# A change to a kernel

A Trainium2 kernel in raw Bass. Each change is traced through the code before it is run; then its result is given, and at the end why.

## The inputs

From the reference program:

~~~python
kernel_name = 'mk_macaron_d1_jaxref_r8_d4f7f5'
_drawn_inputs = setup_inputs
def setup_inputs(seed: int=0):
    np.random.seed(seed)
    _w = jnp.asarray
    def _L0_attn_setup():
        import jax, jax.numpy as jnp
        import numpy as np
        import math
        N_HEADS = 16
        def _rope_cache(seq_len, head_dim, dtype):
            half = head_dim // 2
            inv_freq = 1.0 / 10000.0 ** (jnp.arange(half, dtype=jnp.float32) / half)
            t = jnp.arange(seq_len, dtype=jnp.float32)
            freqs = jnp.einsum('t,f->tf', t, inv_freq)
            cos = jnp.repeat(jnp.cos(freqs), 2, axis=-1).astype(dtype)
            sin = jnp.repeat(jnp.sin(freqs), 2, axis=-1).astype(dtype)
            return (cos, sin)
        def _rotate_half(x):
            x1 = x[..., ::2]
            x2 = x[..., 1::2]
            return jnp.stack((-x2, x1), axis=-1).reshape(x.shape)
        key = jax.random.key(seed)
        ks = jax.random.split(key, 5)
        B, T, D = (2, 256, 256)
        s = 1.0 / math.sqrt(D)
        return {'x': jax.random.normal(ks[0], (B, T, D), dtype=jnp.float32), 'Wq': jax.random.normal(ks[1], (D, D), dtype=jnp.float32) * s, 'Wk': jax.random.normal(ks[2], (D, D), dtype=jnp.float32) * s, 'Wv': jax.random.normal(ks[3], (D, D), dtype=jnp.float32) * s, 'Wo': jax.random.normal(ks[4], (D, D), dtype=jnp.float32) * s}
    _L0_attn_in = _L0_attn_setup()
    def _L0_ffn_setup():
        import jax, jax.numpy as jnp
        import numpy as np
        HIDDEN = 256
        INTER = 704
        B, S = (2, 256)
        def _ternary(key, shape):
            return jax.random.randint(key, shape, -1, 2).astype(jnp.float32)
        key = jax.random.key(seed)
        ks = jax.random.split(key, 7)
        x = jax.random.normal(ks[0], (B, S, HIDDEN), dtype=jnp.float32)
        gate_w = _ternary(ks[1], (INTER, HIDDEN))
        up_w = _ternary(ks[2], (INTER, HIDDEN))
        down_w = _ternary(ks[3], (HIDDEN, INTER))
        gate_s = jax.random.uniform(ks[4], (INTER,), minval=0.01, maxval=0.1, dtype=jnp.float32)
        up_s = jax.random.uniform(ks[5], (INTER,), minval=0.01, maxval=0.1, dtype=jnp.float32)
        down_s = jax.random.uniform(ks[6], (HIDDEN,), minval=0.01, maxval=0.1, dtype=jnp.float32)
        return {'x': x, 'gate_w': gate_w, 'up_w': up_w, 'down_w': down_w, 'gate_s': gate_s, 'up_s': up_s, 'down_s': down_s}
    _L0_ffn_in = _L0_ffn_setup()
    _d = {'L0_attn_x': _L0_attn_in['x'], 'L0_attn_Wq': _L0_attn_in['Wq'], 'L0_attn_Wk': _L0_attn_in['Wk'], 'L0_attn_Wv': _L0_attn_in['Wv'], 'L0_attn_Wo': _L0_attn_in['Wo'], 'L0_ffn_gate_w': _L0_ffn_in['gate_w'], 'L0_ffn_up_w': _L0_ffn_in['up_w'], 'L0_ffn_down_w': _L0_ffn_in['down_w'], 'L0_ffn_gate_s': _L0_ffn_in['gate_s'], 'L0_ffn_up_s': _L0_ffn_in['up_s'], 'L0_ffn_down_s': _L0_ffn_in['down_s']}
    _x0 = _d['L0_attn_x']
    _d['L0_attn_x'] = jax.random.normal(jax.random.fold_in(jax.random.key(seed), 1), (4, 1024, 256), dtype=_x0.dtype)
    del _x0
    return _d
def setup_inputs(seed=0):
    import zlib
    import numpy as np
    out = dict(_drawn_inputs(seed))
    spreads = {}
    factors = {}
    for name, (base, spread) in spreads.items():
        noise = np.random.default_rng([zlib.crc32(name.encode()), seed]).standard_normal(out[name].shape)
        drawn = base * np.exp(spread * noise) if base else spread * noise
        out[name] = jnp.asarray(drawn.astype(out[name].dtype))
    for name, factor in factors.items():
        out[name] = (out[name] * factor).astype(out[name].dtype)
    return out
~~~

## The kernel

This version passes the check below. Parts that the changes do not touch are left out, as marked.

~~~python
from contextlib import ExitStack
import numpy as np
import concourse.bass as bass
from concourse import mybir
from concourse.alu_op_type import AluOpType as ALU
F32 = mybir.dt.float32
F32R = mybir.dt.float32r
BF16 = mybir.dt.bfloat16
ACT = mybir.ActivationFunctionType
AX = mybir.AxisListType.X
P = 128
B, T, D = 4, 1024, 256
H, HD = 16, 16
INTER = 704
NT = B * T // P
BT = T // P
NI = 6
GUW = 2 * INTER
NG = 4
LAG = 1
# ... lines 21 to 31 left out
    def wait(self, *toks):
        for tok in toks:
            if tok is None:
                continue
            sem, val = tok
            if self.seen.get(sem, 0) < val:
                self.seen[sem] = val
                self.ops.append((None, sem, val))
    def do(self, fn, sem=None, by=1, general=False):
        self.ops.append((fn, sem, by) if not general else (fn, sem, by, True))
        if sem is not None:
            sem.n += by
            return (sem, sem.n)
        return None
    def mark(self):
        return len(self.ops)
# ... lines 48 to 58 left out
class Ring:
    def __init__(self, bufs):
        self.bufs = bufs
        self.free = [[] for _ in bufs]
        self.at = -1
    def take(self):
        self.at = (self.at + 1) % len(self.bufs)
        return self.at, self.bufs[self.at], self.free[self.at]
def macaron(nc, x_in, wgu, wd, wqkv, wo, gsc, usc, dsc, ident_in, cos_in, sin_in, strip_in, out):
    ctx = ExitStack()
    with ctx:
        mem_base = 16512
        cursor = [mem_base]
        def place(name, shape, dt=F32, at=None):
            size = int(np.prod(shape[1:])) * (2 if dt == BF16 else 4)
            off = cursor[0] if at is None else at
            t = nc.alloc_sbuf_tensor_at(name, list(shape), dt, offset=off)
            if at is None:
                cursor[0] = (off + size + 31) // 32 * 32
                assert cursor[0] <= 229344, (name, cursor[0])
            return t
        sems = {}
        def sem(name):
            if name not in sems:
                sems[name] = Sem(ctx.enter_context(nc.semaphore(name)))
            return sems[name]
        PE, DVE, ACTE, POOL, SP = Queue(), Queue(), Queue(), Queue(), Queue()
        tn, ve, sc, gp = nc.tensor, nc.vector, nc.scalar, nc.gpsimd
        psum = ctx.enter_context(nc.psum_tensor("psum", [P, 8, 512], F32))
        X = place("X", [P, NT, D])
        IDT = place("IDT", [P, P])
# ... lines 90 to 92 left out
        DS = place("DS", [P, D])
        GS = place("GS", [P, NI])
        US = place("US", [P, NI])
# ... lines 96 to 98 left out
        FS = place("FS", [1, 1])
        FLAG = place("FLAG", [1, 2], mybir.dt.int32)
        WQH = place("WQH", [P, 2, 768], F32R)
# ... lines 102 to 108 stand in the diff
            toks = [(s, s.n) for s in sems.values() if s.n]
            for q in (PE, DVE, ACTE, POOL, SP):
                q.wait(*toks)
        def load(name, dst, src):
            return SP.do(lambda: nc.sync.dma_start(dst, src), sem(name), 16)
# ... lines 114 to 117 left out
        def banks(*ids):
            r = Ring([psum[:, i, :] for i in ids])
            r.free = [psfree[i] for i in ids]
            return r
        def release(free, *toks):
            free[:] = [t for t in toks if t is not None]
        def layernorm_stats(tiles, ST, MV, VE, RS, free, tag):
            n = len(tiles)
            DVE.wait(*free)
            for i, t in enumerate(tiles):
                DVE.wait(xtok[t])
                a = DVE.do(lambda i=i, t=t: ve.bn_stats(ST[:, i, :], X[:, t, :]), sem("dve_bn" + tag))
            DVE.wait(a)
            for i in range(n):
                a = DVE.do(lambda i=i: ve.bn_aggr(MV[:, i, :], ST[:, i, :]), sem("dve_bn" + tag))
            DVE.wait(a)
            v = DVE.do(lambda: ve.tensor_scalar(VE[:, 0:n], MV[:, 0:n, 1], EPS, None, ALU.add), sem("dve_var" + tag))
            POOL.wait(v, nh_tok)
            return POOL.do(lambda: gp.tensor_tensor(RS[:, 0:n], VE[:, 0:n], NH[:, 0:n], ALU.pow), sem("pool_rstd" + tag))
        def normalise(i, t, XN, MV, RS, rstd, tag):
            DVE.wait(rstd)
            return DVE.do(lambda: ve.tensor_scalar(XN[:, i, :], X[:, t, :], MV[:, i, 0:1], RS[:, i:i + 1],
# ... lines 140 to 151 stand in the diff
            d = DVE.do(lambda: ve.tensor_scalar(FL[:, 2:4], FL[:, 0:2], 0.0, None, ALU.not_equal), sem("dve_flag"))
            PE.wait(d, nh_tok)
            bank, free = psum[:, 6, :], psfree[6]
            PE.wait(*free)
            t = PE.do(lambda: tn.matmul(bank[0:1, 0:2], ONE[:, 0:1], FL[:, 2:4], start=True, stop=True), sem("pe_flag"))
            DVE.wait(t)
            d = DVE.do(lambda: ve.tensor_reduce(out=FS[0:1, 0:1], in_=bank[0:1, 0:2], axis=AX, op=ALU.add), sem("dve_flag"))
            release(free, d)
            DVE.wait(d)
# ... lines 161 to 228 stand in the diff
            hl_tok, hh_tok = {}, {}
            st_free = []
            xn_tok = {}
            rstd = {}
            def ln_stats(c):
# ... lines 234 to 246 stand in the diff
                        PE.wait(xn_tok[c, i])
                        tok = PE.do(lambda kt=kt, i=i, bank=bank: tn.transpose(
# ... lines 249 to 267 stand in the diff
                return tok
            def gate_up(c, i):
                _, gb, gfree = gu.take()
                gt = up_matmuls(c, 2 * P * i, gb, gfree)
                if i < 5:
                    _, ub, ufree = gu.take()
                    ut = up_matmuls(c, 2 * P * i + P, ub, ufree)
                    gp_, up_ = slice(0, P), slice(0, P)
                else:
                    ub, ut = gb, gt
# ... lines 278 to 297 stand in the diff
                if i == 5:
                    gu_tok[c] = ut
            def down(c, pr):
                _, bank, free = dn.take()
                PE.wait(*free)
                for tt in range(2):
# ... lines 304 to 311 stand in the diff
                                start=(n == 0), stop=(n == 17)), sem("pe_dn" + tag) if last else None,
                                general=w is WDL)
# ... lines 314 to 320 stand in the diff
                release(free, d)
                t = 4 * c + 2 * pr
                POOL.wait(d, xn_tok[c, 3])
                a = POOL.do(lambda: gp.tensor_tensor(X[:, t:t + 2, :], X[:, t:t + 2, :], t2[:, :, :], ALU.add),
                            sem("pool_x" + tag))
                release(tfree, a)
                xtok[t] = xtok[t + 1] = a
# ... lines 328 to 410 stand in the diff
            np_free, nm_free = {0: [], 1: []}, {0: [], 1: []}
            nm_dma = {}
            def qkv_steps(b, pr):
                t0 = BT * b + 2 * pr
                tiles = [t0, t0 + 1]
                s = {}
                def stats():
                    s["rstd"] = layernorm_stats(tiles, ST, MV, VE, RS, st_free, "_a")
# ... lines 419 to 428 stand in the diff
                    PE.wait(*free)
                    tok = product(bank, i, 0, 512, k, hi, lo, WQH, WQL, wq_tok)
                    t = 2 * pr + i
                    DVE.wait(tok, tab, *t1_free)
# ... lines 433 to 439 stand in the diff
                    for g in range(NG):
                        POOL.wait(*r_read.get(NG * b + g - 6, []))
                    POOL.wait(d)
# ... lines 443 to 449 stand in the diff
                                dst[:, :, :, e0], v1[:, :, :, e0], v2[:, :, :, e1], ALU.add), sem("pool_r"))
                    release(t1_free, r)
                    r_tok[b, pr] = r
                def val():
                    k, hi, lo, lfree = s["lh"]
                    _, bank, free = misc.take()
                    PE.wait(*free)
# ... lines 457 to 463 stand in the diff
                    release(free, v_tok[b])
                return [stats, norm, turn, lambda: qk(0), lambda: qk(1), val]
            def lhs_parts(src, ready, done):
                _, bank, free = misc.take()
                k, _, lfree = lh.take()
                PE.wait(ready, *free)
# ... lines 470 to 477 left out
                ACTE.wait(tok, *lfree)
                hi = ACTE.do(lambda: sc.activation(LH[k][:, :, :, :], b4, ACT.Copy), sem("act_lh"))
# ... lines 480 to 484 left out
            def product(dst, i, col, n, k, hi, lo, wh, wl, wtok):
                m = 0
                PE.wait(*wtok)
                for kt in range(2):
                    for x, w, need in ((LH, wh, hi), (LL, wh, lo), (LH, wl, hi)):
                        PE.wait(need)
                        tok = PE.do(lambda kt=kt, x=x, w=w, m=m: tn.matmul(
                            dst, x[k][:, kt, i, :], w[:, kt, col:col + n], start=(m == 0), stop=(m == 5)),
                            sem("pe_proj") if m == 5 else None)
                        m += 1
                return tok
            def stack_steps(gr, half):
                b, g = divmod(gr, NG)
                s = {}
                GH, GL, g_read = GH2[half], GL2[half], g_free[half]
                def turn():
                    _, bank, free = misc.take()
                    PE.wait(r_tok[b, 2 * half], r_tok[b, 2 * half + 1], *free)
                    for i in range(4):
                        src = R[gr % 6][:, 4 * half + i, :, :].rearrange("p a n -> p (a n)")
                        tok = PE.do(lambda i=i, src=src: tn.transpose(bank[:, i * P:(i + 1) * P], src, IDT[:, :]),
                                    sem("pe_zT") if i == 3 else None)
                    r_read.setdefault(gr, []).append(tok)
                    ACTE.wait(tok, *g_read)
                    hi = ACTE.do(lambda: sc.activation(GH[:, :], bank, ACT.Copy), sem("act_gh"))
                    DVE.wait(hi, *g_read)
                    lo = DVE.do(lambda: ve.tensor_tensor(GL[:, :], bank, f32(GH[:, :]), ALU.subtract), sem("dve_gl"))
                    release(free, lo)
                    s["parts"] = hi, lo
                def move():
# ... lines 515 to 517 left out
                    for slot, (qs, ks) in enumerate(((GH, GH), (GH, GL), (GL, GH))):
                        for p in range(2):
                            o = 32 * slot
                            todo.append((q[o:o + 32, p, n], qs[32 * p:32 * p + 32, :]))
                            for hh in range(2):
                                i, o = 64 + 32 * p + 16 * hh, 32 * slot + 16 * hh
                                todo.append((k[o:o + 16, p, hh, n], ks[i:i + 16, :]))
# ... lines 525 to 531 stand in the diff
                    release(g_read, *toks)
                    qk_tok[gr, half] = toks
                return [turn, move]
            g_free = [[], []]
            def max_steps(gr):
                q, k = Q[gr % 2], K[gr % 2]
                np_, nm = NP[gr % 2], NM[gr % 2]
                def score(t, ch, h):
                    c2 = t // 4
                    p, hh = divmod(h, 2)
                    n = 512 if ch < c2 else (t % 4 + 1) * P
                    nn = max(n, 256)
                    _, bank, free = sm.take()
                    PE.wait(*qk_tok[gr, ch], *qk_tok[gr, c2], *free)
# ... lines 546 to 553 left out
                    else:
                        DVE.wait(tab)
# ... lines 556 to 605 left out
            def units(gr):
                return [(gr, c2, j) for c2 in range(2) for j in range(4 * c2 + 4)]
            def expo_steps(u):
# ... lines 609 to 616 left out
                def head(h):
                    p, hh = divmod(h, 2)
                    _, bank, free = st.take()
                    PE.wait(nm_dma[gr, c2], *qk_tok[gr, c2], *qk_tok[gr, j // 4], *free)
                    tok = PE.do(lambda: tn.matmul(
                        bank[:, base:512], kk[0:100, p, hh, j * P:(j + 1) * P],
                        q[0:100, p, 512 * c2 + base:512 * c2 + 512], start=True, stop=True), sem("pe_st"))
                    ACTE.wait(tok, *pt_free[k])
# ... lines 625 to 627 left out
                    if h == 3:
# ... lines 629 to 632 left out
                        if d >= 0:
                            POOL.wait(e)
# ... lines 635 to 640 left out
            def weigh(done):
                (gr, c2, j), k, skip, n, e = done
                b, g = divmod(gr, NG)
                if j == 0:
                    _, bank, free = ob.take()
# ... lines 646 to 652 stand in the diff
                    v = V[b % 2][:, j, col:col + 32]
                    tok = PE.do(lambda h=h, v=v: tn.matmul(
# ... lines 655 to 658 left out
                if last:
                    ACTE.wait(tok, *os_free)
                    o_tok[gr, c2] = ACTE.do(lambda: sc.activation(OS[:, :], bank, ACT.Copy), sem("act_o"))
                    release(free, o_tok[gr, c2])
            os_free, rc_free = [], []
            o_tok = {}
            def divide(gr, c2):
                b, g = divmod(gr, NG)
                _, bank, free = misc.take()
                PE.wait(o_tok[gr, c2], *free)
# ... lines 669 to 674 left out
                r = DVE.do(lambda: ve.reciprocal(RC[:, :], v[:, :, 16]), sem("dve_rc"))
                DVE.wait(r, *on_free[b % 2])
# ... lines 677 to 688 left out
                def turn():
                    dst = []
                    s["lh"] = lhs_parts(lambda i, kt: ON[b % 2][:, t + i, kt * P:(kt + 1) * P], on_tok[b], dst)
                    release(on_free[b % 2], *dst)
# ... lines 693 to 709 left out
            def spread(steps, a, z):
                return [(a + (z - a) * (i + 0.5) / len(steps), f) for i, f in enumerate(steps)]
            def spread_by(steps, a, z):
                whole, at, plan = sum(n for n, _ in steps), 0, []
                for n, f in steps:
                    plan.append((a + (z - a) * (at + n / 2) / whole, f))
                    at += n
                return plan
            late = {}
            def timetable(gr):
                b, g = divmod(gr, NG)
                plan = [(0.55, lambda: divide(gr, 0))]
# ... lines 722 to 729 left out
                if gr + 2 < 4 * NG:
                    turn, move = stack_steps(gr + 2, 0)
                    turn1, move1 = stack_steps(gr + 2, 1)
                    plan += [(0.62, turn), (0.73, move), (0.93, turn1)]
# ... lines 734 to 790 stand in the diff
        def _(eng):
            SP.play(eng)
        @block.gpsimd
        def _(eng):
            POOL.play(eng)
        @block.scalar
        def _(eng):
            ACTE.play(eng)
        @block.vector
        def _(eng):
            DVE.play(eng)
        @block.tensor
        def _(eng):
# ... lines 804 to 813 left out
def rope_tables():
    half = HD // 2
# ... lines 816 to 827 left out
    gt, ut = a["ffn_gate_w"].T, a["ffn_up_w"].T
# ... lines 829 to 833 left out
    wd = np.zeros((NI * P, D), np.float32)
# ... lines 835 to 837 left out
    us = np.zeros((P, NI), np.float32)
# ... lines 839 to 867 left out
~~~

## The check

Each version is built for the chip and then run in the instruction-level simulator with its race detector on. The run must end, and the outputs must be finite and agree with the reference within bounds. A version can fail by a data race, a semaphore race, a deadlock, NaN or inf, wrong values, a read of memory that it has not written, or a refusal by the build. The simulator fills memory that was never written with NaN and refuses most reads of bytes that still belong to an earlier tile.

## Change 1, to the kernel above

~~~diff
--- before.py
+++ after.py
@@ -102,7 +102,48 @@
         WQL = place("WQL", [P, 2, 768], F32R)
         WOH = place("WOH", [P, 2, D], F32R)
         WOL = place("WOL", [P, 2, D], F32R)
-        region = cursor[0]
+        raw1 = cursor[0]
+        R = [place(f"R{i}", [P, BT, 2, 64]) for i in range(4)]
+        V = [place("V0", [P, BT, 288])]
+        XNA = place("XNa", [P, 2, D])
+        LH = [place("LH", [P, 2, 2, P], F32R)]
+        LL = [place("LL", [P, 2, 2, P], F32R)]
+        rot = cursor[0]
+        T1 = place("T1", [P, 32, HD])
+        T2A = place("T2a", [P, 32, HD])
+        rest1 = cursor[0]
+        R += [place(f"R{i}", [P, BT, 2, 64]) for i in range(4, 6)]
+        qk0 = cursor[0]
+        Q = [place("Q0", [P, 2, T], F32R)]
+        K = [place("K0", [P, 2, 2, T], F32R)]
+        q1 = cursor[0]
+        Q += [place("Q1", [P, 2, T], F32R)]
+        vk1 = cursor[0]
+        V += [place("V1", [P, BT, 288])]
+        K += [place("K1", [P, 2, 2, T], F32R)]
+        gsplit = cursor[0]
+        GH2 = [place(f"GH{i}", [P, 512], F32R) for i in range(2)]
+        GL2 = [place(f"GL{i}", [P, 512], F32R) for i in range(2)]
+        pt0 = cursor[0]
+        ONR = place("ONR", [2, 2 * T], F32R, at=pt0)
+        PT = [place(f"PT{i}", [P, 4, 512]) for i in range(3)]
+        on0 = cursor[0]
+        ON = [place(f"ON{i}", [P, BT, D]) for i in range(2)]
+        os0 = cursor[0]
+        OS = place("OS", [P, 512])
+        NMT = Ring([place("NMT", [8, 512], F32R)])
+        NP_AT = cursor[0]
+        NP = [place(f"NP{i}", [P, 2, 8, 4]) for i in range(2)]
+        NM = [place(f"NM{i}", [P, 2, 4, 4, 2], F32R) for i in range(2)]
+        RC = place("RC", [P, 16])
+        ST = place("STa", [P, 2, 6])
+        MV = place("MVa", [P, 2, 2])
+        VE = place("VEa", [P, 2])
+        RS = place("RSa", [P, 2])
+        STF = place("STf", [P, 4, 6])
+        MVF = place("MVf", [P, 4, 2])
+        VEF = place("VEf", [P, 4])
+        RSF = place("RSf", [P, 4])
         def f32(ap):
             return ap.bitcast(F32)
         def barrier():
@@ -140,12 +181,12 @@
                                                    ALU.subtract, ALU.mult), sem("dve_xn" + tag))
         POOL.do(lambda: gp.memset(ONE[:, :], 1.0), sem("pool_const"))
         nh_tok = POOL.do(lambda: gp.memset(NH[:, :], -0.5), sem("pool_const"))
-        marks, flag_tok = [], []
+        marks, flag_tok, raw_read, over = [], [], [], {}
         def weights_flag(WGL, WDL, wgl_tok, wdl_tok):
-            DVE.wait(wgl_tok)
+            DVE.wait(*wgl_tok)
             DVE.do(lambda: ve.tensor_reduce(out=FL[:, 0:1], in_=f32(WGL[:, :, :]), axis=mybir.AxisListType.XY, op=ALU.max,
                                             apply_absolute_value=True), sem("dve_flag"))
-            DVE.wait(wdl_tok)
+            DVE.wait(*wdl_tok)
             d = DVE.do(lambda: ve.tensor_reduce(out=FL[:, 1:2], in_=f32(WDL[:, :, :]), axis=mybir.AxisListType.XY,
                                                 op=ALU.max, apply_absolute_value=True), sem("dve_flag"))
             DVE.wait(d)
@@ -161,68 +202,101 @@
             d = DVE.do(lambda: ve.tensor_copy(FLAG[0:1, 0:1], FS[0:1, 0:1]), sem("dve_flag"))
             flag_tok.append(d)
         def ffn(ph):
-            cursor[0] = region
             tag = f"_f{ph}"
-            WGH = place("WGH" + tag, [P, 2, GUW], F32R)
-            WGL = place("WGL" + tag, [P, 2, GUW], F32R)
-            WDH = place("WDH" + tag, [P, NI, D], F32R)
-            WDL = place("WDL" + tag, [P, NI, D], F32R)
-            XN = place("XNf" + tag, [P, 4, D])
-            XH = [place(f"XHf{i}" + tag, [P, 2, 512], F32R) for i in range(2)]
-            XL = [place(f"XLf{i}" + tag, [P, 2, 512], F32R) for i in range(2)]
-            G = Ring([place(f"G{i}" + tag, [P, 512]) for i in range(2)])
-            HF = Ring([place(f"HF{i}" + tag, [P, 512]) for i in range(2)])
-            HH = [place(f"HH{i}" + tag, [P, NI, 512], F32R) for i in range(2)]
-            HL = [place(f"HL{i}" + tag, [P, NI, 512], F32R) for i in range(2)]
-            T2 = Ring([place(f"T2{i}" + tag, [P, 2, D]) for i in range(2)])
-            ST = place("STf" + tag, [P, 4, 6])
-            MV = place("MVf" + tag, [P, 4, 2])
-            VE = place("VEf" + tag, [P, 4])
-            RS = place("RSf" + tag, [P, 4])
-            RG = place("RG" + tag, [P, 2, GUW])
-            RD = place("RD" + tag, [P, NI, D])
-            if ph == 1:
-                RQ = place("RQ" + tag, [P, 2, 768])
-                RO = place("RO" + tag, [P, 2, D])
-            xt = banks(0, 1)
-            gu = banks(2, 3, 4, 5)
-            dn = banks(6, 7)
-            if ph == 1:
+            here = [None]
+            def lay(name, shape, dt=F32, at=None):
+                if at is not None:
+                    here[0] = at
+                size = int(np.prod(shape[1:])) * 4
+                t = place(name + tag, shape, dt, at=here[0])
+                here[0] += size
+                return t
+            first = ph == 1
+            RG = lay("RG", [P, 2, GUW], at=raw1)
+            if first:
+                RD = lay("RD", [P, NI, D])
+                RQ = lay("RQ", [P, 2, 768])
+                RO = lay("RO", [P, 2, D])
+                assert here[0] <= rot
+                WGH = lay("WGH", [P, 2, GUW], F32R, at=rest1)
+                WGL = lay("WGL", [P, 2, GUW], F32R)
+                WDH = lay("WDH", [P, NI, D], F32R)
+            else:
+                WGH = lay("WGH", [P, 2, GUW], F32R)
+                RD = lay("RD", [P, NI, D], at=rest1)
+                WGL = lay("WGL", [P, 2, GUW], F32R, at=qk0)
+                WDH = lay("WDH", [P, NI, D], F32R)
+            WDL = lay("WDL", [P, NI, D], F32R)
+            XN = lay("XN", [P, 4, D], at=None if first else rot)
+            XH, XL, HH, HL = [], [], [], []
+            for i in range(2):
+                XH.append(lay(f"XH{i}", [P, 2, 512], F32R, at=None if first else (on0, gsplit)[i]))
+                XL.append(lay(f"XL{i}", [P, 2, 512], F32R))
+            G = [lay(f"G{i}", [P, 512], at=None if first or i else q1) for i in range(2)]
+            HF = [lay(f"HF{i}", [P, 512]) for i in range(2)]
+            for i in range(2):
+                HH.append(lay(f"HH{i}", [P, NI, 512], F32R, at=None if first else (pt0, vk1)[i]))
+                HL.append(lay(f"HL{i}", [P, NI, 512], F32R))
+            T2 = [lay(f"T2{i}", [P, 2, D], at=None if first or i else os0) for i in range(2)]
+            if first:
+                assert here[0] <= NP_AT
+            G, HF, T2 = Ring(G), Ring(HF), Ring(T2)
+            ST, MV, VE, RS = STF, MVF, VEF, RSF
+            xt = banks(5, 6)
+            gu = banks(1, 2, 3, 4)
+            dn = banks(0, 7)
+            need = (lambda name: []) if first else (lambda name: over[name]())
+            wg_cols = [(0, 384), (384, 768), (768, 1152), (1152, GUW)]
+            wd_rows = [(0, 3), (3, NI)]
+            tk = {"id": None, "sc": None, "ds": None}
+            rg_tok, rd_tok, wgh_tok, wgl_tok, wdh_tok, wdl_tok = {}, {}, {}, {}, {}, {}
+            def load_gate_up():
+                src = wgu.rearrange("(k p) n -> p k n", p=P)
+                SP.wait(*need("RG"))
+                for i, (a, z) in enumerate(wg_cols):
+                    rg_tok[i] = load(f"dma_rg{i}" + tag, RG[:, :, a:z], src[:, :, a:z])
+            def load_down():
+                src = wd.rearrange("(k p) n -> p k n", p=P)
+                SP.wait(*need("RD"))
+                for i, (a, z) in enumerate(wd_rows):
+                    rd_tok[i] = load(f"dma_rd{i}" + tag, RD[:, a:z, :], src[:, a:z, :])
+            def loads():
                 def load_x(c):
                     tok = load(f"dma_x{c}", X[:, 4 * c:4 * c + 4, :], xsrc[:, 4 * c:4 * c + 4, :])
                     for t in range(4 * c, 4 * c + 4):
                         xtok[t] = tok
                 load_x(0)
-                id_tok = load("dma_id", IDT[:, :], ident_in)
-            else:
-                id_tok = None
-            rg_tok = load("dma_rg", RG[:, :, :], wgu.rearrange("(k p) n -> p k n", p=P))
-            if ph == 1:
+                tk["id"] = ACTE.do(lambda: nc.scalar.dma_start(IDT[:, :], ident_in), sem("dma_id"), 16)
+                load_gate_up()
                 load("dma_sc", GS[:, :], gsc)
-                sc_tok = load("dma_sc", US[:, :], usc)
+                tk["sc"] = load("dma_sc", US[:, :], usc)
                 load_x(1)
-            else:
-                sc_tok = None
-            rd_tok = load("dma_rd", RD[:, :, :], wd.rearrange("(k p) n -> p k n", p=P))
-            if ph == 1:
-                ds_tok = load("dma_ds", DS[:, :], dsc.unsqueeze(0).broadcast_to([P, D]))
+                load_down()
+                tk["ds"] = load("dma_ds", DS[:, :], dsc.unsqueeze(0).broadcast_to([P, D]))
                 for c in range(2, 8):
                     load_x(c)
-                rq_tok = load("dma_rq", RQ[:, :, :], wqkv.rearrange("(k p) n -> p k n", p=P))
-                ro_tok = load("dma_ro", RO[:, :, :], wo.rearrange("(k p) n -> p k n", p=P))
+                tk["rq"] = load("dma_rq", RQ[:, :, :], wqkv.rearrange("(k p) n -> p k n", p=P))
+                tk["ro"] = load("dma_ro", RO[:, :, :], wo.rearrange("(k p) n -> p k n", p=P))
                 load("dma_tab", COS[:, :, :], cos_in)
                 load("dma_tab", SIN[:, :, :], sin_in)
                 load("dma_tab", STRIP[:, :], strip_in)
-            else:
-                ds_tok = None
             def split(dst_h, dst_l, raw, tok, name):
-                DVE.wait(tok)
+                DVE.wait(tok, *need("QK0"))
                 h = DVE.do(lambda: ve.tensor_copy(dst_h, raw), sem("dve_wh" + name))
-                POOL.wait(h)
+                POOL.wait(h, *need("QK0"))
                 return h, POOL.do(lambda: gp.tensor_tensor(dst_l, raw, f32(dst_h), ALU.subtract), sem("pool_wl" + name))
-            for i in range(2):
-                DVE.do(lambda i=i: ve.memset(f32(HH[i][0:64, 5, :]), 0.0), sem("dve_hz" + tag))
-                hz = DVE.do(lambda i=i: ve.memset(f32(HL[i][0:64, 5, :]), 0.0), sem("dve_hz" + tag))
+            def split_gate_up(i):
+                c = slice(*wg_cols[i])
+                wgh_tok[i], wgl_tok[i] = split(WGH[:, :, c], WGL[:, :, c], RG[:, :, c], rg_tok[i], tag)
+            def split_down(i):
+                c = slice(*wd_rows[i])
+                wdh_tok[i], wdl_tok[i] = split(WDH[:, c, :], WDL[:, c, :], RD[:, c, :], rd_tok[i], tag)
+            hz = {}
+            def clear():
+                for i in range(2):
+                    DVE.wait(*need(f"HH{i}"))
+                    DVE.do(lambda i=i: ve.memset(f32(HH[i][0:64, 5, :]), 0.0), sem("dve_hz" + tag))
+                    hz[i] = DVE.do(lambda i=i: ve.memset(f32(HL[i][0:64, 5, :]), 0.0), sem("dve_hz" + tag))
             pe_xT = {}
             xh_tok, xl_tok = {}, {}
             gu_tok, dn_tok = {}, {}
@@ -234,13 +308,13 @@
                 rstd[c] = layernorm_stats(range(4 * c, 4 * c + 4), ST, MV, VE, RS, st_free, tag)
             def ln_norm(c, i):
                 if i == 0:
-                    DVE.wait(pe_xT.get((c - 1, 1)))
+                    DVE.wait(pe_xT.get((c - 1, 1)), *need("XN"))
                 xn_tok[c, i] = normalise(i, 4 * c + i, XN, MV, RS, rstd[c], tag)
                 if i == 3:
                     release(st_free, xn_tok[c, i])
-            def transposes(c):
-                PE.wait(id_tok)
-                for kt in range(2):
+            def transposes(c, kts=(0, 1)):
+                PE.wait(tk["id"])
+                for kt in kts:
                     _, bank, free = xt.take()
                     PE.wait(*free)
                     for i in range(4):
@@ -249,19 +323,20 @@
                             bank[:, i * P:(i + 1) * P], XN[:, i, kt * P:(kt + 1) * P], IDT[:, :]),
                             sem("pe_xT" + tag) if i == 3 else None)
                     pe_xT[c, kt] = tok
-                    ACTE.wait(tok, gu_tok.get(c - 2))
+                    ACTE.wait(tok, gu_tok.get(c - 2), *need(f"XH{c % 2}"))
                     xh_tok[c, kt] = ACTE.do(lambda kt=kt, bank=bank: sc.activation(
                         XH[c % 2][:, kt, :], bank, ACT.Copy), sem("act_xh" + tag))
-                    DVE.wait(xh_tok[c, kt], gu_tok.get(c - 2))
+                    DVE.wait(xh_tok[c, kt], gu_tok.get(c - 2), *need(f"XH{c % 2}"))
                     xl_tok[c, kt] = DVE.do(lambda kt=kt, bank=bank: ve.tensor_tensor(
                         XL[c % 2][:, kt, :], bank, f32(XH[c % 2][:, kt, :]), ALU.subtract), sem("dve_xl" + tag))
                     release(free, xl_tok[c, kt])
             def up_matmuls(c, col, bank, free):
-                PE.wait(wgh_tok, wgl_tok, *free)
+                part = next(i for i, (a, z) in enumerate(wg_cols) if a <= col < z)
+                PE.wait(wgh_tok[part], wgl_tok[part], *free)
                 parts = [(WGH, XH, 0, xh_tok), (WGL, XH, 0, xh_tok), (WGH, XL, 0, xl_tok),
                          (WGH, XH, 1, xh_tok), (WGL, XH, 1, xh_tok), (WGH, XL, 1, xl_tok)]
-                for n, (w, x, kt, need) in enumerate(parts):
-                    PE.wait(need[c, kt])
+                for n, (w, x, kt, ready) in enumerate(parts):
+                    PE.wait(ready[c, kt])
                     tok = PE.do(lambda kt=kt, w=w, x=x, n=n: tn.matmul(
                         bank, w[:, kt, col:col + P], x[c % 2][:, kt, :], start=(n == 0), stop=(n == 5)),
                         sem("pe_gu" + tag) if n == 5 else None, general=w is WGL)
@@ -278,20 +353,20 @@
                     gp_, up_ = slice(0, 64), slice(64, P)
                 _, g, gf = G.take()
                 _, hf, hfree = HF.take()
-                ACTE.wait(gt, sc_tok, *gf)
+                ACTE.wait(gt, tk["sc"], *gf, *need("G"))
                 a = ACTE.do(lambda: sc.activation(g[up_, :], gb[gp_, :], ACT.Silu, scale=GS[gp_, i:i + 1]),
                             sem("act_silu" + tag))
                 if i < 5:
                     release(gfree, a)
-                DVE.wait(a, ut, sc_tok, *hfree)
+                DVE.wait(a, ut, tk["sc"], *hfree, *need("G"))
                 h = DVE.do(lambda: ve.scalar_tensor_tensor(hf[up_, :], ub[up_, :], US[up_, i:i + 1], g[up_, :],
                                                            ALU.mult, ALU.mult), sem("dve_h" + tag))
                 release(ufree if i < 5 else gfree, h)
                 release(gf, h)
-                DVE.wait(h, hz, dn_tok.get((c - 2, 1)))
+                DVE.wait(h, hz[c % 2], dn_tok.get((c - 2, 1)), *need(f"HH{c % 2}"))
                 hh_tok[c, i] = DVE.do(lambda: ve.tensor_copy(HH[c % 2][up_, i, :], hf[up_, :]), sem("dve_hh" + tag))
                 q, en, name = (POOL, gp, "pool_hl") if i < 5 else (DVE, ve, "dve_hl")
-                q.wait(hh_tok[c, i], dn_tok.get((c - 2, 1)))
+                q.wait(hh_tok[c, i], hz[c % 2], dn_tok.get((c - 2, 1)), *need(f"HH{c % 2}"))
                 hl_tok[c, i] = q.do(lambda: en.tensor_tensor(
                     HL[c % 2][up_, i, :], hf[up_, :], f32(HH[c % 2][up_, i, :]), ALU.subtract), sem(name + tag))
                 release(hfree, hl_tok[c, i])
@@ -304,8 +379,8 @@
                     n = 0
                     s = slice((2 * pr + tt) * P, (2 * pr + tt + 1) * P)
                     for i in range(NI):
-                        for h, w, need in ((HH, WDH, hh_tok), (HH, WDL, hh_tok), (HL, WDH, hl_tok)):
-                            PE.wait(need[c, i], wdl_tok, wdh_tok)
+                        for h, w, ready in ((HH, WDH, hh_tok), (HH, WDL, hh_tok), (HL, WDH, hl_tok)):
+                            PE.wait(ready[c, i], wdl_tok[i // 3], wdh_tok[i // 3])
                             last = n == 17 and tt == 1
                             tok = PE.do(lambda tt=tt, i=i, h=h, w=w, n=n, s=s: tn.matmul(
                                 bank[:, tt * D:(tt + 1) * D], h[c % 2][:, i, s], w[:, i, :],
@@ -314,7 +389,7 @@
                             n += 1
                 dn_tok[c, pr] = tok
                 _, t2, tfree = T2.take()
-                DVE.wait(tok, ds_tok, *tfree)
+                DVE.wait(tok, tk["ds"], *tfree, *need("T2"))
                 d = DVE.do(lambda: ve.scalar_tensor_tensor(
                     t2[:, :, :], bank.rearrange("p (a b) -> p a b", a=2), 0.5,
                     DS[:, :].unsqueeze(1).broadcast_to([P, 2, D]), ALU.mult, ALU.mult), sem("dve_t2" + tag))
@@ -328,83 +403,71 @@
                 if ph == 2:
                     SP.wait(a)
                     SP.do(lambda: nc.sync.dma_start(xdst[:, t:t + 2, :], X[:, t:t + 2, :]), sem("dma_out"), 16)
-            ln_stats(0)
-            for i in range(4):
-                ln_norm(0, i)
-            transposes(0)
-            wgh_tok, wgl_tok = split(WGH[:, :, :], WGL[:, :, :], RG[:, :, :], rg_tok, tag)
-            wdh_tok, wdl_tok = split(WDH[:, :, :], WDL[:, :, :], RD[:, :, :], rd_tok, tag)
-            if ph == 1:
-                weights_flag(WGL, WDL, wgl_tok, wdl_tok)
-            else:
+            def start():
+                return [lambda: ln_stats(0), lambda: ln_norm(0, 0), lambda: ln_norm(0, 1), lambda: ln_norm(0, 2),
+                        lambda: ln_norm(0, 3), lambda: transposes(0, (0,)), lambda: transposes(0, (1,))]
+            def prepare():
+                return ([lambda i=i: split_gate_up(i) for i in range(4)] + [lambda i=i: split_down(i) for i in range(2)])
+            def main(side, begin):
+                side = list(side)
+                clear()
+                if not first:
+                    marks.append(PE.mark())
+                for c in range(8):
+                    if first and c == 1:
+                        weights_flag(WGL, WDL, list(wgl_tok.values()), list(wdl_tok.values()))
+                        PE.wait(flag_tok[0])
+                        marks.append(PE.mark())
+                    for i in range(NI):
+                        gate_up(c, i)
+                        if c >= begin and side:
+                            side.pop(0)()
+                        if c < 7 and i == 0:
+                            ln_stats(c + 1)
+                        if i in (1, 2):
+                            if c < 7:
+                                ln_norm(c + 1, 2 * i - 2)
+                                ln_norm(c + 1, 2 * i - 1)
+                            if c:
+                                down(c - 1, i - 1)
+                        if c < 7 and i in (2, 3):
+                            transposes(c + 1, (i - 2,))
+                    if first and c == 1:
+                        wq = split(WQH[:, :, :], WQL[:, :, :], RQ[:, :, :], tk["rq"], "_q")
+                        wo_ = split(WOH[:, :, :], WOL[:, :, :], RO[:, :, :], tk["ro"], "_o")
+                        raw_read.extend([*wgl_tok.values(), *wdl_tok.values(), wq[1], wo_[1]])
+                assert not side
+                down(7, 0)
+                down(7, 1)
                 marks.append(PE.mark())
-            for c in range(8):
-                if ph == 1 and c == 1:
-                    PE.wait(flag_tok[0])
-                    marks.append(PE.mark())
-                gate_up(c, 0)
-                gate_up(c, 1)
-                if c:
-                    down(c - 1, 0)
-                    down(c - 1, 1)
-                if c < 7:
-                    ln_stats(c + 1)
-                for i in range(2, 6):
-                    gate_up(c, i)
-                    if c < 7:
-                        ln_norm(c + 1, i - 2)
-                if c < 7:
-                    transposes(c + 1)
-                if ph == 1 and c == 1:
-                    split(WQH[:, :, :], WQL[:, :, :], RQ[:, :, :], rq_tok, "_q")
-                    split(WOH[:, :, :], WOL[:, :, :], RO[:, :, :], ro_tok, "_o")
-            down(7, 0)
-            down(7, 1)
-            marks.append(PE.mark())
+            return loads, load_gate_up, load_down, prepare, start, main
         def attention():
-            cursor[0] = region
-            R = [place(f"R{i}", [P, BT, 2, 64]) for i in range(6)]
-            V = [place(f"V{i}", [P, BT, 288]) for i in range(2)]
-            Q = [place(f"Q{i}", [P, 2, T], F32R) for i in range(2)]
-            K = [place(f"K{i}", [P, 2, 2, T], F32R) for i in range(2)]
-            GH2 = [place(f"GH{i}", [P, 512], F32R) for i in range(2)]
-            GL2 = [place(f"GL{i}", [P, 512], F32R) for i in range(2)]
-            PT = [place(f"PT{i}", [P, 4, 512]) for i in range(3)]
-            ONR = place("ONR", [2, 2 * T], F32R, at=cursor[0] - 8192)
-            ON = [place(f"ON{i}", [P, BT, D]) for i in range(2)]
-            XN = place("XNa", [P, 2, D])
-            LH = [place("LH", [P, 2, 2, P], F32R)]
-            LL = [place("LL", [P, 2, 2, P], F32R)]
-            T1 = place("T1", [P, 32, HD])
-            T2 = place("T2a", [P, 32, HD])
-            OS = place("OS", [P, 512])
-            NP = [place(f"NP{i}", [P, 2, 8, 4]) for i in range(2)]
-            NM = [place(f"NM{i}", [P, 2, 4, 4, 2], F32R) for i in range(2)]
-            NMT = Ring([place("NMT", [8, 512], F32R)])
-            RC = place("RC", [P, 16])
-            ST = place("STa", [P, 2, 6])
-            MV = place("MVa", [P, 2, 2])
-            VE = place("VEa", [P, 2])
-            RS = place("RSa", [P, 2])
             st = banks(0, 1)
             sm = banks(2, 3, 4)
             misc = banks(5, 6)
             ob = banks(7)
             lh = Ring([0])
-            for i in range(2):
-                vone = POOL.do(lambda i=i: gp.memset(V[i][:, :, :], 1.0), sem("pool_ones"))
-            POOL.do(lambda: gp.memset(f32(ONR[:, :]), 1.0), sem("pool_ones"))
-            for i in range(2):
-                kz = POOL.do(lambda i=i: gp.memset(f32(K[i][:, :, :, :]), 0.0), sem("pool_ones"))
-            SP.wait(kz)
-            for i in range(2):
+            vone, one = {}, {}
+            def values_ones(i):
+                POOL.wait(*raw_read)
+                vone[i] = POOL.do(lambda: gp.memset(V[i][:, :, :], 1.0), sem("pool_ones"))
+            def keys_ones(i, zero):
+                SP.wait(zero)
                 for hh in range(2):
                     o = 96 + 2 * hh
-                    one = SP.do(lambda i=i, hh=hh, o=o: nc.sync.dma_start(
-                        f32(K[i][o:o + 2, :, hh, :]), f32(ONR[:, :]).rearrange("r (p n) -> r p n", p=2)), sem("dma_one"), 16)
+                    one[i] = SP.do(lambda i=i, hh=hh, o=o: nc.sync.dma_start(
+                        f32(K[i][o:o + 2, :, hh, :]), f32(ONR[:, :]).rearrange("r (p n) -> r p n", p=2)),
+                        sem("dma_one"), 16)
+            def constants():
+                ones = POOL.do(lambda: gp.memset(f32(ONR[:, :]), 1.0), sem("pool_ones"))
+                zero = DVE.do(lambda: ve.memset(f32(K[0][:, :, :, :]), 0.0), sem("dve_kz"))
+                SP.wait(ones)
+                keys_ones(0, zero)
+                keys_ones(1, POOL.do(lambda: gp.memset(f32(K[1][:, :, :, :]), 0.0), sem("pool_ones")))
+                values_ones(1)
             tab = (sem("dma_tab"), sem("dma_tab").n)
             r_tok, v_tok = {}, {}
-            r_read, v_read = {}, {}
+            r_read, v_read = {g: raw_read for g in range(-6, 0)}, {-2: raw_read}
             xn_free, st_free, t1_free = [], [], []
             qk_tok, qk_free = {}, {(i, j): [] for i in range(2) for j in range(2)}
             on_tok, on_free = {}, {0: [], 1: []}
@@ -419,10 +482,10 @@
                 def norm():
                     DVE.wait(*xn_free)
                     for i, t in enumerate(tiles):
-                        s["xn"] = normalise(i, t, XN, MV, RS, s["rstd"], "_a")
+                        s["xn"] = normalise(i, t, XNA, MV, RS, s["rstd"], "_a")
                     release(st_free, s["xn"])
                 def turn():
-                    s["lh"] = lhs_parts(lambda i, kt: XN[:, i, kt * P:(kt + 1) * P], s["xn"], xn_free)
+                    s["lh"] = lhs_parts(lambda i, kt: XNA[:, i, kt * P:(kt + 1) * P], s["xn"], xn_free)
                 def qk(i):
                     k, hi, lo, lfree = s["lh"]
                     _, bank, free = misc.take()
@@ -433,7 +496,7 @@
                     ps = bank.rearrange("p (h d) -> p h d", d=HD)
                     DVE.do(lambda: ve.tensor_tensor(T1[:, :, :], ps, COS[:, t, :].unsqueeze(1).broadcast_to([P, 32, HD]),
                                                     ALU.mult), sem("dve_rope"))
-                    d = DVE.do(lambda: ve.tensor_tensor(T2[:, :, :], ps,
+                    d = DVE.do(lambda: ve.tensor_tensor(T2A[:, :, :], ps,
                                                         SIN[:, t, :].unsqueeze(1).broadcast_to([P, 32, HD]),
                                                         ALU.mult), sem("dve_rope"))
                     release(free, d)
@@ -443,7 +506,7 @@
                     for g in range(NG):
                         dst = R[(NG * b + g) % 6][:, t, :, :].rearrange("p a (h d) -> p a h d", d=HD)
                         v1 = T1[:, :, :].rearrange("p (a h) d -> p a h d", a=2)[:, :, 4 * g:4 * g + 4, :]
-                        v2 = T2[:, :, :].rearrange("p (a h) d -> p a h d", a=2)[:, :, 4 * g:4 * g + 4, :]
+                        v2 = T2A[:, :, :].rearrange("p (a h) d -> p a h d", a=2)[:, :, 4 * g:4 * g + 4, :]
                         for e in range(2):
                             e0, e1 = slice(8 * e, 8 * e + 8), slice(8 - 8 * e, 16 - 8 * e)
                             r = POOL.do(lambda dst=dst, v1=v1, v2=v2, e0=e0, e1=e1: gp.tensor_tensor(
@@ -457,7 +520,7 @@
                     for i in range(2):
                         tok = product(bank[:, i * D:(i + 1) * D], i, 512, 256, k, hi, lo, WQH, WQL, wq_tok)
                     release(lfree, tok)
-                    ACTE.wait(tok, vone, *v_read.get(b - 2, []))
+                    ACTE.wait(tok, vone[b % 2], *v_read.get(b - 2, []))
                     v_tok[b] = ACTE.do(lambda: sc.activation(
                         V[b % 2][:, 2 * pr:2 * pr + 2, 0:272].rearrange("p a (h n) -> p a h n", n=17)[:, :, :, 0:16],
                         bank.rearrange("p (a h n) -> p a h n", a=2, n=16), ACT.Copy), sem("act_v"))
@@ -525,7 +588,7 @@
                     toks = []
                     for queue, eng, part, ds in ((SP, nc.sync, todo[:CUT], sem(f"dma_qk{half}")),
                                                  (POOL, nc.gpsimd, todo[CUT:], sem(f"dma_qkp{half}"))):
-                        queue.wait(*s["parts"], one, *qk_free[gr % 2, half])
+                        queue.wait(*s["parts"], one[gr % 2], *qk_free[gr % 2, half])
                         for dst, src in part:
                             tok = queue.do(lambda eng=eng, dst=dst, src=src: eng.dma_start(f32(dst), f32(src)), ds, 16)
                         toks.append(tok)
@@ -646,7 +709,7 @@
                     PE.wait(*free)
                     obank[0] = (bank, free)
                 bank, free = obank[0]
-                PE.wait(e, v_tok[b], vone)
+                PE.wait(e, v_tok[b], vone[b % 2])
                 last = j == 4 * c2 + 3
                 for h in range(4):
                     col = 17 * (4 * g + h)
@@ -734,57 +797,83 @@
                     late[gr + 1] += [(0.06, move1)]
                 side = []
                 if b + 1 < B:
-                    for pr in {0: (0,), 1: (1, 2), 2: (3,), 3: ()}[g]:
+                    for pr in ((0,), (1, 2), (3,), ())[g]:
                         side += qkv_steps(b + 1, pr)
                 if b:
-                    for pr in {0: (0,), 1: (), 2: (1,), 3: (2, 3)}[g]:
+                    for pr in ((0,), (), (1,), (2, 3))[g] if b + 1 < B else ((0,), (1,), (2, 3), ())[g]:
                         side += oproj_steps(b - 1, pr)
                 plan += spread(side, 0.15, 0.95)
+                if gr == 4 * NG - 2:
+                    plan += [(0.97, load_gate_up2), (0.98, load_down2)]
+                if gr == 4 * NG - 1:
+                    plan += spread(prepare2(), 0.1, 0.6) + spread(start2(), 0.6, 0.95)
                 return sorted(plan, key=lambda x: x[0])
-            for pr in range(4):
-                for f in qkv_steps(0, pr):
+            over.update(
+                RG=lambda: [t for g in range(12, 16) for t in r_read[g]] + v_read[2],
+                RD=lambda: r_read[10] + r_read[11],
+                QK0=lambda: qk_free[0, 0] + qk_free[0, 1],
+                XN=lambda: t1_free,
+                XH0=lambda: on_free[0],
+                XH1=lambda: g_free[0] + g_free[1],
+                G=lambda: qk_free[1, 0] + qk_free[1, 1],
+                HH0=lambda: pt_free[0] + pt_free[1] + pt_free[2],
+                HH1=lambda: v_read[3] + qk_free[1, 0] + qk_free[1, 1],
+                T2=lambda: os_free + NMT.free[0])
+            def early():
+                return [lambda: values_ones(0)] + qkv_steps(0, 0) + qkv_steps(0, 1)
+            def run():
+                constants()
+                for f in stack_steps(0, 0) + qkv_steps(0, 2) + qkv_steps(0, 3):
                     f()
-            for half in range(2):
-                for f in stack_steps(0, half):
-                    f()
-            for tiles, shift, rows in max_steps(0):
+                (tiles, shift, rows), (tiles1, shift1, rows1) = max_steps(0)
                 for _, f in tiles:
                     f()
                 shift()
+                for f in stack_steps(0, 1):
+                    f()
                 rows()
-            for f in stack_steps(1, 0):
-                f()
-            turn, move = stack_steps(1, 1)
-            turn()
-            late[0] = [(0.06, move)]
+                for f in stack_steps(1, 0):
+                    f()
+                turn, move = stack_steps(1, 1)
+                turn()
+                late[0] = spread_by(tiles1, 0.0, 0.25) + [(0.255, shift1), (0.27, rows1), (0.06, move)]
+                groups()
+            def tail():
+                out = [lambda: divide(4 * NG - 1, 1)]
+                for pr in range(4):
+                    out += oproj_steps(B - 1, pr)
+                return out
             pend = []
-            for gr in range(4 * NG):
-                plan = timetable(gr)
-                us = units(gr)
-                room = [512 - max(j - 4 * c2, 0) * P for _, c2, j in us]
-                room = [n + 150 for n in room]
-                at = 0
-                for n, u in enumerate(us):
-                    for h, step in enumerate(expo_steps(u)):
-                        step()
-                        now = (sum(room[:n]) + room[n] * (h + 1) / 4) / sum(room)
-                        while at < len(plan) and plan[at][0] < now:
-                            plan[at][1]()
-                            at += 1
-                        if h == 0 and len(pend) > LAG:
-                            weigh(pend.pop(0))
-                assert at == len(plan)
-            while pend:
-                weigh(pend.pop(0))
-            divide(4 * NG - 1, 1)
-            for pr in range(4):
-                for f in oproj_steps(B - 1, pr):
-                    f()
-        ffn(1)
+            def groups():
+                for gr in range(4 * NG):
+                    plan = timetable(gr)
+                    us = units(gr)
+                    room = [512 - max(j - 4 * c2, 0) * P for _, c2, j in us]
+                    room = [n + 150 for n in room]
+                    at = 0
+                    for n, u in enumerate(us):
+                        for h, step in enumerate(expo_steps(u)):
+                            step()
+                            now = (sum(room[:n]) + room[n] * (h + 1) / 4) / sum(room)
+                            while at < len(plan) and plan[at][0] < now:
+                                plan[at][1]()
+                                at += 1
+                            if h == 0 and len(pend) > LAG:
+                                weigh(pend.pop(0))
+                    assert at == len(plan)
+                while pend:
+                    weigh(pend.pop(0))
+            return early, run, tail
+        loads1, _, _, prepare1, start1, main1 = ffn(1)
+        loads2, load_gate_up2, load_down2, prepare2, start2, main2 = ffn(2)
+        early, run, tail = attention()
+        loads1()
+        for f in start1() + prepare1():
+            f()
+        main1(early(), 3)
         barrier()
-        attention()
-        barrier()
-        ffn(2)
+        run()
+        main2(tail(), 0)
         SP.wait((sem("dma_out"), sem("dma_out").n))
         block = ctx.enter_context(nc.Block())
         @block.sync
~~~

### Trace

1. Hunks, in order.
- `-102`: one fixed SBUF layout from `raw1` on (R, V, XNA, LH, LL, T1, T2A, Q, K, GH2, GL2, PT, ON and the rest). ONR moves to `pt0`; STF, MVF, VEF and RSF are added.
- `-140`: `raw_read` and `over` appear; `weights_flag` takes lists.
- `-161`: `ffn` lays its tiles over the attention tiles. Banks become xt 5,6, gu 1-4 and dn 0,7. Loads and splits become chunks inside closures.
- `-234` to `-314`: waits gain `need(...)`, per-part weight tokens and `hz[c % 2]`.
- `-328`: `main(side, begin)` interleaves side steps; attention constants become closures with `vone[i]` and `one[i]`.
- `-419` to `-457`: XNA, T2A, `vone[b % 2]`.
- `-525`, `-646`: `one[gr % 2]`, `vone[b % 2]`.
- `-734`: the timetable loads and prepares ffn 2; `over` is filled. The driver calls `ffn(1)`, `ffn(2)`, `attention()`, then `loads1()`, start and prepare, `main1(early(), 3)`, `barrier()`, `run()`, `main2`.

2. Space, as offsets from `raw1`. R0-R3 take 16384, V0 9216 (25600), XNA 2048, LH and LL 4096, so `rot` = 31744. T1 and T2A give `rest1` = 35840, and R4, R5 give `qk0` = 44032. Then `q1` = 68608, `vk1` = 76800, `gsplit` = 102400, `pt0` = 110592, `on0` = 135168, `os0` = 151552, `NP_AT` = 155648.
Phase 1 raw tiles: 11264 + 6144 + 6144 + 2048 = 25600, under `rot`. From `rest1`: weights 34816 (70656), XN 4096, XH and XL 16384 (91136), G and HF 8192, HH and HL 49152 (148480), T2 4096, giving 152576, under `NP_AT`. Both asserts hold. The full total needs the left-out lines 90 to 98. Against the old attention layout it grows by 96+32+32+32 = 192 bytes.

3. Does phase 2 overlay live attention bytes?
- RG and WGH fill 22528 bytes over R0-R3 and V0. `RG` waits `r_read[12..15]`, whose slots modulo 6 are 0 to 3, and `v_read[2]`, the last V0 user.
- RD takes 6144 of R4 and R5; `r_read[10]` and `r_read[11]` are slots 4 and 5.
- WGL, WDH and WDL are 23552 inside Q0+K0 (24576), waiting `qk_free[0, ...]`; group 14 is the last even group.
- G and HF are 8192 on Q1. HH0 and HL0 are 24576 on PT. HH1 and HL1 are 24576 inside V1+K1 (25600). T2 is 4096 on OS+NMT.
Each entry in `over` waits on the tile beneath, so this part closes.

4. Early steps during phase 1: `early()` holds 1+6+6 = 13 steps, popped once per `gate_up` from c=3 (30 places). Between `raw1` and `NP_AT` they touch V0, XNA, LH, LL, R0-R3, T1, T2A. All lie below `rest1`, clear of WGH. V0's memset waits `raw_read`, and R writes wait `r_read[-6..-3]`, the same list object, filled at c==1. The SBUF overlay is safe. PSUM: `misc` uses 5,6 and `xt` uses 5,6, but `banks` hands out the shared `psfree[i]` lists, so each take waits the previous reader.

5. What do the early steps read that a DMA wrote? `qk(i)` multiplies PSUM by `COS[:, t, :]` and `SIN[:, t, :]`. These are filled in `loads()` by `load("dma_tab", COS[:, :, :], cos_in)` and its SIN neighbour. The guard is `DVE.wait(tok, tab, *t1_free)`.
`tab` is an unchanged line of `attention()`: `tab = (sem("dma_tab"), sem("dma_tab").n)`. It runs when `attention()` is called. Formerly `ffn(1)` had already emitted three loads of 16, so the value was 48, and a barrier stood in between. Now `early, run, tail = attention()` precedes `loads1()`, and `ffn(1)` itself only defines closures. So `dma_tab.n` is 0 and `tab` is (sem, 0).
`wait` appends only under `if self.seen.get(sem, 0) < val`; 0 < 0 is false, so no wait is emitted.

6. Does something else order those reads after the table DMA? Before c=3, DVE waits on `dma_x*`, `dma_rg*`, `dma_rd*`, `dma_sc`, `dma_ds`, `dma_rq` and `dma_ro`, but never on `dma_tab`. In `loads()` the tables are issued after RQ and RO. The Trainium skill's DMA page says that the ordering an author has is the completion semaphore, and that sharing a queue or engine is no substitute; a completed RO would not cover a later-issued table anyway. The PE token `tok` comes from matmuls on LH, LL, WQH and WQL, none of which depends on the tables. The `barrier()` that collects `dma_tab` is emitted only after `main1` returns, and the first `qk(0)` falls at c=3. So the DVE read of COS and SIN has no edge from the DMA write. The finding stands on every schedule, even if the DMA usually lands long before.

7. The weight tokens `wq_tok` used by `product` are defined in left-out lines, so whether they suffer the same early capture cannot be told.

8. `constants()`: `one[0]` is (dma_one, 32) and `one[1]` is (dma_one, 64), all on one semaphore. SP issues all four DMAs before `stack_steps(0, 0)` makes SP and POOL wait for 32. By the skill's account, increments of two DMAs in flight on one semaphore can fill each other's count, so K1's DMAs can help meet the wait meant for K0's. This is a possible semaphore race, and it is met only in `run()`, after the barrier.

9. ONR now lies on PT0, the first `PT` slot. Group 0's first exponent writes PT0 after `qk_tok[0, ...]`, which carries `one[0]` but not `one[1]`; the K1 DMAs read ONR from the same bytes. No printed wait joins them to that ACT write. This is a second possible race, also later.

10. Other places. `clear()` for phase 2 waits `need("HH0")` and `need("HH1")`. `split` covers QK0 on both DVE and POOL. Chunk `part` for col 1280 falls in (1152, 1408), and col 384 in (384, 768); each 128-wide column block stays inside its chunk, since every bound is a multiple of 128. `wdl_tok[i // 3]` matches `wd_rows`. ffn 2 reuses DS, GS, US and IDT, loaded in phase 1 before the barrier. No deadlock shows: tokens are read after they are made.

11. Ranking: the unguarded COS/SIN read in the early `qk` steps comes first in time and depends on no schedule. The `dma_one` counts and the ONR/PT0 overlap come later. The values would probably be right, since the tables are loaded early, so the expected failure is the race detector reporting a DMA write and a vector read that nothing orders.

Verdict before the run: it fails with a data race (chance of passing: 8 in 100).

### Result

The version failed with a data race.

~~~text
RaceCondition: Single-core race (core 0)
READ(COS_51) without proper synchronization with prior op WRITE(COS_51) that updates dma_tab to 16, but this READ only waited on dma_tab >= 0. The prior op is SDMA packets on HWDGE queue of SP (qSPDynamicHW) engines 0,1,2,3,4,5,6,7,8,9,10,11,12,13,14,15 (#19 on engine 0).
Prior Instruction I-174 :  SP DMACopy out=[dt.float32@COS_51_set:[[128, 128], [1, 128]]] in=[dt.float32@cos_set:[[128, 128], [1, 128]]] queue=qSPDynamicHW mode=Copy oob_is_err=True cce_op=AluOpType.bypass single_packet=False ant_dge_precooked=True  update:S[dma_tab]+=16
Current Instruction I-4989 : DVE TensorTensor wait:S[pe_proj]>=1 out=[dt.float32@T1_74_set:[[512, 128], [1, 512]]] in=[dt.float32@psum_set+3072:[[4096, 128], [1, 512]], dt.float32@COS_51_set:[[128, 128], [0, 32], [1, 16]]] op=AluOpType.mult  update:S[dve_rope]++1
~~~

## Trying a fix

Steps 5 and 6: `COS_51` is read by DVE I-4989 under `dma_tab >= 0`, after SP's I-174 wrote it. `tab` must hold 48, which also mends the `max_steps` wait. Steps 7 to 9 get a `raw_read` wait, a `dma_one` semaphore per key tile, and an ACT wait.

~~~diff
--- before.py
+++ after.py
@@ -458,5 +458,5 @@
                     one[i] = SP.do(lambda i=i, hh=hh, o=o: nc.sync.dma_start(
                         f32(K[i][o:o + 2, :, hh, :]), f32(ONR[:, :]).rearrange("r (p n) -> r p n", p=2)),
-                        sem("dma_one"), 16)
+                        sem(f"dma_one{i}"), 16)
             def constants():
                 ones = POOL.do(lambda: gp.memset(f32(ONR[:, :]), 1.0), sem("pool_ones"))
@@ -466,5 +466,5 @@
                 keys_ones(1, POOL.do(lambda: gp.memset(f32(K[1][:, :, :, :]), 0.0), sem("pool_ones")))
                 values_ones(1)
-            tab = (sem("dma_tab"), sem("dma_tab").n)
+            tab = (sem("dma_tab"), 48)
             r_tok, v_tok = {}, {}
             r_read, v_read = {g: raw_read for g in range(-6, 0)}, {-2: raw_read}
@@ -491,5 +491,5 @@
                     _, bank, free = misc.take()
                     PE.wait(*free)
-                    tok = product(bank, i, 0, 512, k, hi, lo, WQH, WQL, wq_tok)
+                    tok = product(bank, i, 0, 512, k, hi, lo, WQH, WQL, [*wq_tok, *raw_read])
                     t = 2 * pr + i
                     DVE.wait(tok, tab, *t1_free)
@@ -838,4 +838,5 @@
                 turn()
                 late[0] = spread_by(tiles1, 0.0, 0.25) + [(0.255, shift1), (0.27, rows1), (0.06, move)]
+                ACTE.wait(*one.values())
                 groups()
             def tail():
~~~

Three table loads of 16 make 48, and nothing raises `dma_tab` later, so the wait is met and covers both tables. Each `one[i]` then counts only its own two DMAs. The added waits are on work that does not depend on the waiter, so no deadlock shows. One more semaphore is used. The failed run stopped in phase 1; left-out lines of the later overlay could still hide a fault. Chance of passing: 72 in 100.

The patched version passed the check.

The run confirms that the patched version passes; it was not run on a chip. `tab` as 48 cures the reported fault, and nothing of the change is given up. The `max_steps` wait needed no mending: `barrier()` already put `dma_tab` at 48 on DVE before `run()`. The `raw_read` wait guesses at left-out `wq_tok`. No run shows that it, the `dma_one{i}` hunk and the ACT wait were each needed.

## Why change 1 failed

The deciding rule is from the DMA page of the Trainium skill: the ordering an author has is the completion semaphore. A wait for a count of 0 supplies none.

In the old kernel the three loads were queued before `attention()` ran, giving 48, and a barrier stood between them and the first read.

On a chip the read could return stale tables if the load were late; a landed load is likely, but not run.

The trace in hindsight. The forecast was right. Step 5 decided it, and step 6 ruled out another order. Step 8's shared `dma_one` was not reported by the failing run, which stopped earlier; by the rule for waits, K1's increments are safe only if ordered after the wait or after the increments it counts, and no printed line does either. The patched version separates the semaphores. Step 9 is closed in the patched version by the ACT wait, but whether it was a fault is not shown. It did not weigh that within one ring a later packet's write comes after an earlier packet's read. The moves on SP that `qk_tok[0, ...]` counts follow K1's DMAs on the same queue, so where they share rings they already order the reads of ONR before the ACT write. `CUT` and the spread over engines are not printed, and `pt_free` and `nm_dma` rest on left-out lines.

Step 7 could not see `wq_tok`, but the printed lines order the weights without it. Before the first `qk(0)`, `down(2, 0)` makes PE wait for `hh_tok[2, i]` and `hl_tok[2, i]`, which DVE and POOL make after the splits of WQH and WQL. The `raw_read` wait is therefore not needed for those reads.

To carry over. When emission becomes closures run later, check every token built from a semaphore's current count: capturing it before the loads are queued gives 0, and the wait vanishes. Check too that a barrier which used to cover the read still precedes it, or that a wait for the full completion count takes its place.
